# A change to a kernel

A Trainium2 kernel in raw Bass. Each change is traced through the code before it is run; then its result is given, and at the end why.

## The inputs

The reference program's inputs, by name, type and shape:

~~~text
x: float32 [6250, 64]
src: int32 [200000]
dst: int32 [200000]
edge_attr_32: float32 [200000, 32]
edge_weight: float32 [200000]
L0_gnn_pw1: float32 [64, 64]
L0_gnn_pb1: float32 [64]
L0_gnn_pw2: float32 [64, 64]
L0_gnn_pb2: float32 [64]
L0_gnn_fw1: float32 [64, 64]
L0_gnn_fb1: float32 [64]
L0_gnn_fw2: float32 [64, 64]
L0_gnn_fb2: float32 [64]
L0_gnn_cw1: float32 [128, 64]
L0_gnn_cb1: float32 [64]
L0_gnn_cw2: float32 [64, 1]
L0_gnn_cb2: float32 [1]
L0_gnn_ow1: float32 [64, 64]
L0_gnn_ob1: float32 [64]
L0_gnn_ow2: float32 [64, 64]
L0_gnn_ob2: float32 [64]
L1_gnn_W_m1: float32 [160, 80]
L1_gnn_b_m1: float32 [80]
L1_gnn_W_m2: float32 [80, 64]
L1_gnn_b_m2: float32 [64]
L1_gnn_W_c1: float32 [128, 96]
L1_gnn_b_c1: float32 [96]
L1_gnn_W_c2: float32 [96, 64]
L1_gnn_b_c2: float32 [64]
L2_gnn_W1: float32 [64, 64]
L2_gnn_b1: float32 [64]
L2_gnn_gamma1: float32 [64]
L2_gnn_beta1: float32 [64]
L2_gnn_W2: float32 [64, 64]
L2_gnn_b2: float32 [64]
L2_gnn_gamma2: float32 [64]
L2_gnn_beta2: float32 [64]
L3_gnn_W1_1: float32 [64, 64]
L3_gnn_W2_1: float32 [64, 64]
L3_gnn_W1_2: float32 [64, 64]
L3_gnn_W2_2: float32 [64, 64]
~~~

## The kernel

This version passes the check below. Parts that the changes do not touch are left out, as marked.

~~~python
from contextlib import ExitStack
import concourse.bass as bass
from concourse import mybir
F32 = mybir.dt.float32
I32 = mybir.dt.int32
BF16 = mybir.dt.bfloat16
F16 = mybir.dt.float16
ALU = mybir.AluOpType
ACT = mybir.ActivationFunctionType
AX = mybir.AxisListType.X
P = 128
N = 6250
E = 200000
D = 64
DE = 32
NT = -(-N // P)
NP = NT * P
WIN = 64
NW = NP + WIN
J = 4
GE = J * P
U = 4
NG = -(-E // (GE * U)) * U
# ... lines 24 to 27 left out
CH = 512
NCH = -(-NP // CH)
# ... lines 30 to 37 left out
class Plan:
    def __init__(self, dense, win, exact, tiles):
        self.dense, self.win, self.exact, self.tiles = dense, win, exact, tiles
        self.quarters = tiles // dense
        self.batch = 4 * dense
        self.width = NT * win
# ... lines 44 to 51 stand in the diff
    return bass.ds(start, size)
def bc(ap, shape):
    return ap.to_broadcast(shape)
class Memory:
    def __init__(self, nc, ctx):
        def sb(name, shape, dt=F32):
            return ctx.enter_context(nc.sbuf_tensor(name, shape, dt))
        self.big = sb("node_arrays", [P, 6 * NW])
        self.C, self.E, self.A, self.D, self.B, self.F = (self.big[:, k * NW:(k + 1) * NW] for k in range(6))
        self.CE, self.AD, self.DBF = self.big[:, 0:2 * NW], self.big[:, 2 * NW:4 * NW], self.big[:, 3 * NW:6 * NW]
# ... lines 62 to 64 left out
        self.dstrel = sb("target_in_window", [P, NG, J])
        self.nodeid = sb("window_node_ids", [WIN, NG])
        self.base_i = sb("window_base", [1, NG], I32)
        self.tile_i = sb("tile_window_base", [1, max(L2_PLAN.tiles, L3_PLAN.tiles)], I32)
        self.onehot = sb("onehot", [P, 2, J, WIN])
# ... lines 70 to 74 left out
        self.ident = sb("identity", [P, P])
# ... lines 76 to 84 left out
        self.ps = [ctx.enter_context(nc.psum_tensor(f"bank{k}", [P, CH], F32)) for k in range(8)]
        self.H = self.F[:, 0:NT * D].rearrange("p (t f) -> p t f", f=D)
        self.TAB = self.F[:, NW // 2:NW // 2 + NT * D].rearrange("p (t f) -> p t f", f=D)
    def carve(self, region, sizes):
        out, at = [], 0
# ... lines 90 to 102 left out
class Chain:
    def __init__(self, eng, sem):
        self.eng, self.sem, self.n = eng, sem, 0
    def __call__(self, ins):
        self.n += 1
        ins.then_inc(self.sem, 1)
        self.eng.wait_ge(self.sem, self.n)
class Stage:
    def __init__(self, nc, name):
        self.nc, self.name, self.all, self.kept = nc, name, [], []
        self.ctx = ExitStack()
    def sem(self, name):
        s = self.ctx.enter_context(self.nc.semaphore(f"{self.name}_{name}"))
        self.all.append(s)
        return s
# ... lines 118 to 121 left out
    def close(self):
        kept = sorted(s.num for s in self.kept)
        if kept:
            self.nc.gpsimd.dma_reset(range(kept[0], kept[-1] + 1))
        for s in self.all:
            self.nc.gpsimd.sem_clear(s)
        self.nc.all_engine_barrier()
        self.ctx.close()
def rows_of(table, cols):
    return table[0:NP, cols[0]:cols[1]].rearrange("(t p) f -> p t f", p=P)
def setup(nc, m, w, ins, dr):
    st = Stage(nc, "setup")
    loads, consts, idz, mins, sent, back, dve = (
        st.sem(n) for n in ("loads", "consts", "ident_zero", "mins", "sent", "back", "dve"))
    rows_in, zero_out = st.sem("rows_in"), st.sem("zero_out")
    per = NG // 98
    rows = m.A[0:98, 0:per * GE].bitcast(I32).rearrange("p (c e) -> p c e", e=GE)
# ... lines 139 to 141 left out
    T = NG * J // 98
# ... lines 143 to 147 left out
    far = m.C[0:1, 4096:4099]
# ... lines 149 to 219 left out
    def __init__(self, nc, m, st, scratch):
        self.nc, self.m, self.scratch = nc, m, scratch
        self.chain, self.var, self.std, self.h = (st.sem(n) for n in ("ln_dve", "ln_var", "ln_std", "ln_h"))
        self.turned, self.stored = st.sem("h_turned"), st.sem("hT_stored")
    def vector(self, v):
        nc, m = self.nc, self.m
        step = Chain(v, self.chain)
        mean, var, std, rstd = (m.stat[:, k, :] for k in range(4))
        scr = self.scratch[:, 0:NT * D].rearrange("p (t f) -> p t f", f=D)
        wide = [P, NT, D]
        step(nc.vector.tensor_reduce(out=mean, in_=m.x[:], axis=AX, op=ALU.add))
# ... lines 231 to 233 left out
        step(nc.vector.tensor_reduce(out=var, in_=scr, axis=AX, op=ALU.add))
# ... lines 235 to 260 left out
    step(nc.vector.scalar_tensor_tensor(out=x, in0=k, scalar=-TWO_PI_HI, in1=x, op0=ALU.mult, op1=ALU.add))
    step(nc.vector.scalar_tensor_tensor(out=x, in0=k, scalar=-TWO_PI_LO, in1=x, op0=ALU.mult, op1=ALU.add))
    return nc.vector.tensor_scalar(x, x, PI_BELOW, -PI_BELOW, ALU.min, ALU.max)
def load_windows(nc, m, sp, ins, dr, sem, n_sem):
    sp.dma_start(m.dstrel[:].bitcast(I32), ins["dst_t"].rearrange("p (g j) -> p g j", j=J)).then_inc(sem, 16)
    sp.dma_start(m.D[:, 0:NG], bc(dr["base_f"], [P, NG])).then_inc(sem, 16)
    sp.dma_start(m.base_i[:], dr["base_i"]).then_inc(sem, 16)
# ... lines 268 to 273 left out
    st = Stage(nc, name + "_win")
    landed, dve = st.sem("landed"), st.sem("dve")
    with nc.Block() as block:
        @block.sync
        def _(sp):
            load_windows(nc, m, sp, ins, dr, landed, 3)
            sp.wait_ge(landed, 48)
        @block.vector
        def _(v):
            step = Chain(v, dve)
            for z in zero:
                step(nc.vector.memset(z, 0.0))
            finish_windows(nc, m, v, step, landed)
# ... lines 287 to 289 left out
        st = Stage(nc, name)
        one_round(st)
        st.close()
        st = Stage(nc, name + "_shift")
# ... lines 294 to 306 left out
    def __init__(self, st, name):
        self.s = st.sem(name)
    def start(self, eng):
        eng.sem_inc(self.s, AHEAD)
    def done(self, eng, g, back=0):
# ... lines 312 to 316 left out
    def __init__(self, i, u, back, per=U, first=0):
        k = u - back
        self.q = i * per + k
        self.g = self.q + first if first else self.q
        self.u, self.b = k % U, k % 2
        self.turn = i * (per // U) + k // U
        self.first = first
# ... lines 324 to 327 left out
    def tiles(self, first=0, n=J):
# ... lines 329 to 340 left out
def gather_program(nc, m, pool, rows, table, idx_set, used, gathered, turns, groups=NG):
# ... lines 342 to 355 left out
def first_ids(nc, m, act, idx_set, first=0):
# ... lines 357 to 369 left out
    for k, source in enumerate(sources):
        last = nc.vector.tensor_copy(m.near[:, k, :], source[:, g.tiles(0, U * J)])
# ... lines 372 to 375 left out
    _, values = nc.values_load_multi_w_load_instructions(
        row[0:1, ds(first, n)], engines=[eng.engine], min_val=0, max_val=N,
        skip_runtime_bounds_check_because=IN_BOUNDS)
# ... lines 379 to 382 left out
    st = Stage(nc, "l0n")
    ln = Nodes(nc, m, st, m.D)
# ... lines 385 to 455 left out
        def _(sp):
            sp.wait_ge(nmd, 2 * NCH)
            sp.dma_start(rows_of(dr["tab0"], (2 * D, 3 * D)), ab3[:, :, 0:D]).then_inc(out, 16)
            sp.dma_start(rows_of(dr["tgt0"], (0, D)), ab3[:, :, D:P]).then_inc(out, 16)
            sp.wait_ge(trig, 1)
            sp.dma_start(rows_of(dr["tab0"], (0, 2 * D)), phn3).then_inc(out, 16)
            sp.wait_ge(out, 48)
    st.close()
def degree_weights(nc, m):
    st = Stage(nc, "dw")
    dve = st.sem("dve")
    rest = m.D[:, 0:NG * J]
    with nc.Block() as block:
        @block.vector
        def _(v):
            step = Chain(v, dve)
            step(nc.vector.memset(m.dw[:, :, 3:4], 1.0))
            step(nc.vector.tensor_copy(rest, m.ew[:]))
            for k in range(3):
                step(nc.vector.tensor_copy(m.dw[:, :, k], rest))
                step(nc.vector.tensor_tensor(rest, rest, m.dw[:, :, k], ALU.subtract))
    st.close()
def layer0_edges(nc, m, w, ins, dr, rounds):
    RW = 3 * D
    rows, trow, ot, win, relu, oh1 = m.carve(m.D, [(P, U * J, RW), (WIN, 2, GE), (WIN, 2, GE), (WIN, 2, D),
                                                   (P, J, D), (P, J * WIN)])
    trow = trow.bitcast(I32)
    oh1 = oh1.bitcast(BF16).rearrange("p (b j w) -> p b j w", b=2, j=J)
    degs = m.A[0:4, :]
    def one_round(st):
# ... lines 486 to 491 left out
        with nc.Block() as block:
            @block.sync
            def _(sp):
                with sp.Fori(0, TURNS) as i:
                    for u in range(U):
# ... lines 497 to 501 left out
                        sp.dma_start(win[:, b, :], dr["tgt0"][ds(base, WIN), :]).then_inc(win_in[b], 16)
            @block.gpsimd
            def _(pool):
                gather_program(nc, m, pool, rows, dr["tab0"], idx_set, seg, gathered, turns)
# ... lines 506 to 545 left out
            def _(v):
                for r in (ot_set, zs_set, ok_set, added):
                    r.start(v)
                def share(at):
# ... lines 550 to 575 left out
                    if g := at(1):
                        z_set.done(v, g.g)
                        zs_set.done(v, g.g, 1)
                        nc.vector.scalar_tensor_tensor(
                            out=relu, in0=m.ps[g.b][:, 0:J * D].rearrange("p (j f) -> p j f", f=D), scalar=0.0,
                            in1=bc(w["row_cw2"][:].unsqueeze(1), [P, J, D]), op0=ALU.max, op1=ALU.mult).then_inc(dve, 1)
                        v.wait_ge(dve, g.g + 1)
# ... lines 583 to 613 stand in the diff
            for c in range(NCH):
                lo, n = chunk(c)
                t, k = lo // P, n // P
# ... lines 617 to 622 stand in the diff
        @block.scalar
        def _(act):
            for c in range(NCH):
# ... lines 626 to 628 left out
                                     bias=w["fb2"][D:P, :]).then_inc(frd, 1)
# ... lines 630 to 635 stand in the diff
                lo, n = chunk(c)
# ... lines 637 to 655 left out
def layer1_nodes(nc, m, w, dr):
    st = Stage(nc, "l1n")
    ln = Nodes(nc, m, st, m.D)
# ... lines 659 to 662 left out
    with nc.Block() as block:
        @block.vector
        def _(v):
            ln.vector(v)
            for c, (t, k) in enumerate(cuts):
                v.wait_ge(tb, c + 1)
                nc.vector.tensor_tensor(tab[:, t:t + k, :],
                                        m.ps[2 + c % 2][:, 0:k * 2 * HM].rearrange("p (t f) -> p t f", f=2 * HM),
                                        bc(w["row_m1"][:].unsqueeze(1), [P, k, 2 * HM]), ALU.add).then_inc(tbd, 1)
        @block.scalar
        def _(act):
            ln.scalar(act)
        @block.tensor
        def _(pe):
            ln.tensor(pe)
            pe.wait_ge(ln.stored, NCH)
# ... lines 679 to 686 left out
        def _(sp):
            sp.wait_ge(tbd, len(cuts))
            sp.dma_start(rows_of(dr["tab1"], (0, HM)), tab[:, :, 0:HM]).then_inc(out, 16)
            sp.dma_start(rows_of(dr["tgt1"], (0, HM)), tab[:, :, HM:2 * HM]).then_inc(out, 16)
            sp.wait_ge(out, 32)
    st.close()
def source_digits(nc, m, step, n, hi, lo, digit):
    step(nc.vector.tensor_single_scalar(digit, m.src[:, 0:n], P.bit_length() - 1, op=ALU.arith_shift_right))
    step(nc.vector.tensor_copy(hi, digit))
    step(nc.vector.tensor_single_scalar(digit, m.src[:, 0:n], P - 1, op=ALU.bitwise_and))
    step(nc.vector.tensor_copy(lo, digit))
def layer1_edges(nc, m, w, ins, dr, rounds):
    K = WIN + DE
    rows, trow, left, right, m1, msg = m.carve(m.D, [
        (P, U * J, HM), (WIN, 2, GE), (K, 2, HM), (K, 2, GE), (HC, 2, GE), (P, 2, J, D)])
    trow = trow.bitcast(I32)
    n = NG * J
    hi, lo, digit = m.C[:, 0:n], m.C[:, n:2 * n], m.C[:, 2 * n:3 * n].bitcast(I32)
    st = Stage(nc, "l1s")
# ... lines 706 to 708 left out
        def _(v):
            step = Chain(v, dve)
            step(nc.vector.memset(m1, 1.0))
            for b in range(2):
                step(nc.vector.tensor_copy(left[WIN:K, b, :], w["w_e"][WIN:K, :]))
            source_digits(nc, m, step, n, hi, lo, digit)
    st.close()
    def one_round(st):
# ... lines 717 to 723 left out
        with nc.Block() as block:
# ... lines 725 to 736 left out
            def _(pool):
                gather_program(nc, m, pool, rows, dr["tab1"], idx_set, pre, gathered, turns)
# ... lines 739 to 792 left out
            def _(v):
                nc.vector.memset(m.hist, 0.0).then_inc(zeroed, 1)
# ... lines 795 to 819 left out
def layer1_out(nc, m, w, dr):
# ... lines 821 to 830 stand in the diff
                t, k = lo // P, n // P
                v.wait_ge(c2, c + 1)
                nc.vector.tensor_tensor(comb[:, t:t + k, :], m.ps[2 + c % 2][:, 0:k * D].rearrange("p (t f) -> p t f", f=D),
                                        bc(w["row_bc2"][:].unsqueeze(1), [P, k, D]), ALU.add).then_inc(c2d, 1)
            v.wait_ge(g, 1)
# ... lines 836 to 841 stand in the diff
                nc.scalar.activation(m.C[0:HC, lo:lo + n], m.ps[c % 2][0:HC, 0:n], ACT.Gelu,
                                     bias=w["b_c1"][:]).then_inc(c1d, 1)
            act.wait_ge(c2d, NCH)
# ... lines 845 to 862 left out
class DenseQuarter:
    def __init__(self, plan, i, u, back):
        k = u - back
        self.plan, self.k = plan, k
        self.q = i * (2 * U) + k
        self.batch = i * 2 + k // U
        self.half, self.r = (k // U) % 2, k % U
        self.i = i
    def tile(self, j):
        return self.i * (2 * U * self.plan.dense) + (self.k * self.plan.dense + j)
# ... lines 873 to 876 left out
class SumBuffers:
    def __init__(self, m, plan):
        n, cols = plan.tiles, plan.batch * plan.win
        if plan.exact:
            self.inc, self.rows, self.mark, self.row1, self.combo, self.hi, self.lo = m.carve(m.AD, [
                (P, 2, NT, cols), (P, U * J, D), (P, 2, plan.width), (P, 2, P), (P, n), (P, n), (P, n)])
# ... lines 883 to 890 stand in the diff
            self.mark = m.marks[:, 0:w2].rearrange("p (b c) -> p b c", b=2)
            self.row1 = m.marks[:, w2:w2 + 2 * P].rearrange("p (b c) -> p b c", b=2)
            self.lo = m.ew[:, 0:n]
# ... lines 894 to 900 stand in the diff
    step(nc.vector.tensor_scalar(tmp, rel, 0.0, None, ALU.is_ge))
    step(nc.vector.scalar_tensor_tensor(out=tmp, in0=rel, scalar=float(plan.win), in1=tmp, op0=ALU.is_lt, op1=ALU.mult))
# ... lines 903 to 942 stand in the diff
    out_rows = D if plan.exact else P
    def one_round(st):
# ... lines 945 to 947 left out
        oh, seg, added, marks, made, kept, product, summed = (Ring(st, n) for n in (
# ... lines 949 to 955 left out
        with nc.Block() as block:
            @block.gpsimd
            def _(pool):
                gather_program(nc, m, pool, buf.rows, dr["tab2"], idx_set, seg, gathered, turns, plan.groups)
# ... lines 960 to 977 left out
            def _(pe):
                for r in (seg, made, product):
                    r.start(pe)
                def share(gather, tiles):
                    new, old = tiles(0), tiles(U)
                    for j in range(dense):
# ... lines 984 to 989 left out
                        if old:
                            k = old.r * dense + j
                            out = m.ps[2 + old.half]
                            cols = plan.batch * win
# ... lines 994 to 1018 left out
            def _(v):
                for r in (oh, added, marks, summed):
                    r.start(v)
                def share(gather, tiles):
# ... lines 1023 to 1030 left out
                    for j in range(dense):
                        if new:
                            n, b, k = new.tile(j), new.mod(j, 2), new.r * dense + j
                            lo, combo, weight = (m.near_tiles[:, a, k:k + 1] for a in range(3))
# ... lines 1035 to 1056 left out
                    if g := gather(0):
                        seg.done(v, g.q, 2)
                        if weighted:
                            near_columns(nc, m, v, g, oh, near, m.dstrel[:].rearrange("p g j -> p (g j)"), m.ew)
                            for j in range(J):
                                target, weight = (m.near[:, a, g.u * J + j:g.u * J + j + 1] for a in range(2))
# ... lines 1063 to 1076 left out
    def shift(step):
        n = plan.tiles
        late = m.dstrel[:, plan.first:NG, :]
        step(nc.vector.tensor_scalar(late, late, float(-WIN), None, ALU.add))
        step(nc.vector.tensor_scalar(buf.rel[:, 0:n], buf.rel[:, 0:n], float(-plan.win), None, ALU.add))
        step(nc.vector.tensor_scalar(m.base_i[:], m.base_i[:], float(WIN), float(N), ALU.add, ALU.min))
        step(nc.vector.tensor_scalar(m.tile_i[:, 0:n], m.tile_i[:, 0:n], float(plan.win), float(N), ALU.add, ALU.min))
# ... lines 1084 to 1106 stand in the diff
        def _(v):
# ... lines 1108 to 1160 stand in the diff
    mean, v_, sd, scale = (col[0:D, k:k + 1] for k in range(4))
    parts = m.F[0:D, NW // 2:NW // 2 + N // 50]
    in_parts = lambda ap: ap[:, 0:N].rearrange("p (a b) -> p a b", b=50)
    b, gamma, beta = w[f"b_g{conv}"], w[f"gamma{conv}"], w[f"beta{conv}"]
    with nc.Block() as block:
# ... lines 1166 to 1173 stand in the diff
            step(nc.vector.tensor_scalar(mean, mean, 1.0 / N, None, ALU.mult))
# ... lines 1175 to 1178 left out
            nc.vector.tensor_scalar(v_, v_, 1.0 / N, EPS, ALU.mult, ALU.add).then_inc(var, 1)
            v.wait_ge(std, 1)
# ... lines 1181 to 1185 left out
            else:
                v.sem_inc(done, 1)
                for c in range(NCH):
                    lo, n = chunk(c)
                    t, k = lo // P, n // P
                    v.wait_ge(turned, c + 1)
                    nc.vector.tensor_tensor(m.H[:, t:t + k, :], m.H[:, t:t + k, :],
                                            m.ps[c % 2][:, 0:k * D].rearrange("p (t f) -> p t f", f=D),
                                            ALU.add).then_inc(stored, 1)
                v.wait_ge(stored, NCH)
# ... lines 1196 to 1198 left out
        def _(act):
            act.wait_ge(var, 1)
            nc.scalar.activation(sd, v_, ACT.Sqrt).then_inc(std, 1)
        @block.tensor
        def _(pe):
            if conv == 1:
                pe.wait_ge(done, 1)
# ... lines 1206 to 1325 stand in the diff
def store_x(m, sp, out_dram, out):
    full = N // P
    sp.dma_start(out_dram[0:full * P, :].rearrange("(t p) f -> p t f", p=P), m.x[:, 0:full, :]).then_inc(out, 16)
    sp.dma_start(out_dram[full * P:N, :], m.x[0:N - full * P, full, :]).then_inc(out, 16)
    sp.wait_ge(out, 32)
def gnn_kernel(nc, a, out, stop=None):
    with ExitStack() as ctx:
        m = Memory(nc, ctx)
        m.gathered = [ctx.enter_context(nc.semaphore(f"gathered{u}")) for u in range(U)]
        m.rounds = ctx.enter_context(nc.sbuf_tensor("rounds", [1, 3], I32))
        m.hist = ctx.enter_context(nc.sbuf_tensor("source_counts", [WIN, P], F32))[:]
        m.dw = m.F[:, 0:2 * NG * J].bitcast(BF16).rearrange("p (t k) -> p t k", k=4)
        w, loads = {}, []
        def weight(name, shape, *parts):
            t = ctx.enter_context(nc.sbuf_tensor("w_" + name, shape, F32))
            w[name] = t
            for where, what in parts:
                loads.append((t[where], what))
# ... lines 1344 to 1348 left out
        al, top, bot = s(None), s(0, D), s(D, P)
        left, right = (al, s(0, D)), (al, s(D, P))
# ... lines 1351 to 1372 left out
        weight("w_c1b", [D, HC], ((al, al), a["L1_gnn_W_c1"][D:2 * D, :]))
# ... lines 1374 to 1393 stand in the diff
        with nc.Block() as block:
            @block.vector
            def _(v):
                step = Chain(v, dve)
                step(nc.vector.memset(w["row_ab"][:], 0.0))
                step(nc.vector.memset(w["row_m1"][:], 0.0))
                step(nc.vector.memset(w["w_m2"][:], 0.0))
        st.close()
        rounds, rounds2, rounds3 = setup(nc, m, w, ins, dr)
        st = Stage(nc, "turns")
# ... lines 1404 to 1406 left out
            def _(v):
                step = Chain(v, dve)
                step(nc.vector.tensor_scalar(w["b_ph"][0:D, :], w["b_ph"][0:D, :], PI / 2, None, ALU.add))
                step(nc.vector.tensor_scalar(w["b_ph"][D:P, :], w["b_ph"][D:P, :], PI, None, ALU.add))
                step(nc.vector.tensor_scalar(w["row_ph"][:, D:P], w["row_ph"][:, D:P], PI / 2, None, ALU.add))
# ... lines 1412 to 1419 left out
                def _(sp):
                    store_x(m, sp, out, o)
            st.close()
            return True
        layer0_nodes(nc, m, w, dr)
# ... lines 1425 to 1432 stand in the diff
        first_windows(nc, m, ins, dr, "l1", [m.E])
        layer1_edges(nc, m, w, ins, dr, rounds)
        layer1_out(nc, m, w, dr)
# ... lines 1436 to 1452 stand in the diff
    import concourse.bacc as bacc
# ... lines 1454 to 1456 left out
    tiles = lambda v: np.ascontiguousarray(v.reshape(NG * J, P).T)
# ... lines 1458 to 1460 left out
    ea = np.pad(a.pop("edge_attr_32"), ((0, pad), (0, 0)))
# ... lines 1462 to 1469 stand in the diff
    for name, v in a.items():
# ... lines 1471 to 1476 left out
~~~

## The check

Each version is built for the chip and then run in the instruction-level simulator with its race detector on. The run must end, and the outputs must be finite and agree with the reference within bounds. A version can fail by a data race, a semaphore race, a deadlock, NaN or inf, wrong values, a read of memory that it has not written, or a refusal by the build. The simulator fills memory that was never written with NaN and refuses most reads of bytes that still belong to an earlier tile. The race detector takes semaphore waits and drains, with what follows from them, as order. Queue order serves between TensorE's matmuls and transposes, except in the row-tile case below; on another engine it does not order a compute instruction's write after an earlier compute instruction's read, whatever the distance. It also counts as data races, when nothing orders them, two engines on one PSUM bank and 32-partition quadrant, reads included; two matmuls from different row tiles of one tiling mode into one bank and quadrant; and two Pool instructions in which different Q7 cores both read or both write the same 16 partitions, the cores being counted from each operand's start partition. A wait on an engine's compute instruction covers its earlier compute instructions. Most reads of SBUF or PSUM bytes last written under another tensor's name are refused, padding included.

## Change 1, to the kernel above

~~~diff
--- before.py
+++ after.py
@@ -44,8 +44,8 @@
         self.first = tiles // J
         self.groups = -(-E // GE) - self.first
         assert tiles % self.batch == 0 and tiles % J == 0 and self.width <= CH
-L2_PLAN = Plan(dense=3, win=7, exact=True, tiles=672)
-L3_PLAN = Plan(dense=6, win=10, exact=False, tiles=936)
+L2_PLAN = Plan(dense=3, win=6, exact=True, tiles=672)
+L3_PLAN = Plan(dense=6, win=8, exact=False, tiles=936)
 def chunk(c):
     return c * CH, min(CH, NP - c * CH)
 def ds(start, size):
@@ -583,31 +583,51 @@
                         zs_set.inc(nc.vector.tensor_reduce(out=m.zsum[:, g.b, :], in_=relu, axis=AX, op=ALU.add))
                 slots(v, share)
     edge_rounds(nc, m, rounds, "l0e", one_round)
-def spread_degrees(nc, m, w):
-    st = Stage(nc, "deg")
-    pr, prd = st.sem("product"), st.sem("product_read")
-    with nc.Block() as block:
-        @block.tensor
-        def _(pe):
-            for c in range(NCH):
-                lo, n = chunk(c)
-                if c >= 2:
-                    pe.wait_ge(prd, c - 1)
-                nc.tensor.matmul(m.ps[c % 2][:, 0:n], w["spread"][:], m.A[0:4, lo:lo + n],
-                                 start=True, stop=True).then_inc(pr, 1)
-        @block.scalar
-        def _(act):
-            for c in range(NCH):
-                lo, n = chunk(c)
-                act.wait_ge(pr, c + 1)
-                nc.scalar.copy(m.B[:, lo:lo + n], m.ps[c % 2][:, 0:n]).then_inc(prd, 1)
-    st.close()
-def layer0_out(nc, m, w):
+class Roots:
+    def __init__(self, nc, m, st, dr, parts):
+        self.nc, self.m, self.dr, self.parts = nc, m, dr, parts
+        self.moved, self.chain, self.degree, self.root, self.inverse = (
+            st.sem("deg_" + n) for n in ("moved", "dve", "degree", "root", "inverse"))
+        self.d = m.onehot[0:NT].rearrange("t b j w -> t (b j w)").rearrange("t (k p) -> t k p", k=4)
+        self.values = self.d[:, 2:4, :] if parts else m.hist[0:NT, :]
+        self.rows = self.dr["roots"][0:2, :] if parts else self.dr["roots"][2:3, :]
+    def sync_in(self, sp):
+        sp.dma_start(self.dr["degs"], self.m.A[0:4, 0:NP]).then_inc(self.moved, 16)
+        sp.wait_ge(self.moved, 16)
+        sp.dma_start(self.d, self.dr["degs"].rearrange("k (t p) -> t k p", p=P)).then_inc(self.moved, 16)
+    def vector(self, v):
+        nc, step = self.nc, Chain(v, self.chain)
+        if self.parts:
+            v.wait_ge(self.moved, 32)
+            d = self.d
+            step(nc.vector.tensor_tensor(d[:, 0, :], d[:, 0, :], d[:, 1, :], ALU.add))
+            step(nc.vector.tensor_tensor(d[:, 2, :], d[:, 0, :], d[:, 2, :], ALU.add))
+            step(nc.vector.tensor_scalar(d[:, 2, :], d[:, 2, :], 1.0, None, ALU.add))
+            nc.vector.tensor_scalar(d[:, 3, :], d[:, 3, :], 1.0, None, ALU.max).then_inc(self.degree, 1)
+        else:
+            nc.vector.tensor_scalar(self.values, self.values, 1.0, None, ALU.max).then_inc(self.degree, 1)
+        v.wait_ge(self.root, 1)
+        nc.vector.reciprocal(self.values, self.values).then_inc(self.inverse, 1)
+    def scalar(self, act):
+        act.wait_ge(self.degree, 1)
+        self.nc.scalar.activation(self.values, self.values, ACT.Sqrt).then_inc(self.root, 1)
+    def sync_out(self, sp):
+        sp.wait_ge(self.inverse, 1)
+        so_far = 32 if self.parts else 0
+        to = self.rows.rearrange("k (t p) -> t k p", p=P)
+        sp.dma_start(to, self.values if self.parts else self.values.unsqueeze(1)).then_inc(self.moved, 16)
+        sp.wait_ge(self.moved, so_far + 16)
+def layer0_out(nc, m, w, dr):
     st = Stage(nc, "l0o")
     mul, fr, frd, o1, o1d, o2, o2d, dve = (
         st.sem(n) for n in ("mul", "freq", "freq_read", "o1", "o1_read", "o2", "o2_read", "dve"))
     O1 = m.D
+    roots = Roots(nc, m, st, dr, parts=True)
     with nc.Block() as block:
+        @block.sync
+        def _(sp):
+            roots.sync_in(sp)
+            roots.sync_out(sp)
         @block.vector
         def _(v):
             nc.vector.tensor_tensor(m.E[:, 0:NP], m.E[:, 0:NP], m.C[:, 0:NP], ALU.mult).then_inc(mul, 1)
@@ -617,6 +637,8 @@
                 v.wait_ge(o2, c + 1)
                 nc.vector.tensor_tensor(m.H[:, t:t + k, :], m.ps[4 + c % 2][:, 0:k * D].rearrange("p (t f) -> p t f", f=D),
                                         bc(w["row_ob2"][:].unsqueeze(1), [P, k, D]), ALU.add).then_inc(o2d, 1)
+                if c == NCH // 2:
+                    roots.vector(v)
             v.wait_ge(o2d, NCH)
             nc.vector.tensor_tensor(m.x[:], m.x[:], m.H, ALU.add).then_inc(dve, 1)
             v.wait_ge(dve, 1)
@@ -630,6 +652,8 @@
                 act.wait_ge(o1, c + 1)
                 nc.scalar.activation(O1[0:D, lo:lo + n], m.ps[2 + c % 2][0:D, 0:n], ACT.Relu,
                                      bias=w["ob1"][:]).then_inc(o1d, 1)
+                if c == NCH // 2 + 1:
+                    roots.scalar(act)
         @block.tensor
         def _(pe):
             for c in range(NCH):
@@ -821,10 +845,17 @@
     st = Stage(nc, "l1o")
     c1, c1d, c2, c2d, g, dve = (st.sem(n) for n in ("c1", "c1_read", "c2", "c2_read", "gelu", "dve"))
     comb = m.D[:, 0:NT * D].rearrange("p (t f) -> p t f", f=D)
+    roots, ahead = Roots(nc, m, st, dr, parts=False), st.sem("ahead")
     with nc.Block() as block:
+        @block.sync
+        def _(sp):
+            sp.dma_start(m.B[0:D, 0:NP], bc(dr["roots"][0:1, :], [D, NP])).then_inc(ahead, 16)
+            roots.sync_out(sp)
+            sp.wait_ge(ahead, 16)
         @block.vector
         def _(v):
             step = Chain(v, dve)
+            roots.vector(v)
             step(nc.vector.tensor_tensor(m.x[:], m.x[:], m.H, ALU.add))
             for c in range(NCH):
                 lo, n = chunk(c)
@@ -836,6 +867,7 @@
             step(nc.vector.tensor_tensor(m.x[:], m.x[:], comb, ALU.add))
         @block.scalar
         def _(act):
+            roots.scalar(act)
             for c in range(NCH):
                 lo, n = chunk(c)
                 act.wait_ge(c1, c + 1)
@@ -883,8 +915,9 @@
             self.table = m.TAB
             self.iota = m.iota
         else:
-            self.table, self.inc, self.rows, self.combo = m.carve(m.DBF, [
-                (P, NT, 3 * D // 2), (P, NT, cols), (P, U * J, D), (P, n)])
+            self.combo = m.F[:, NW - n:]
+            self.table, self.inc, self.rows = m.carve(m.DBF[:, 0:3 * NW - n], [
+                (P, NT, 3 * D // 2), (P, NT, cols), (P, U * J, D)])
             self.table = self.table.bitcast(BF16)
             self.inc = self.inc.bitcast(BF16).rearrange("p t (b c) -> p b t c", b=2)
             w2 = 2 * plan.width
@@ -894,7 +927,8 @@
             self.hi = m.ew[:, n:n + n // 2].bitcast(F16)
             self.iota = m.iota16
         self.scratch = self.combo
-        self.tmp = m.E[:, 2048:2048 + n]
+        self.far = m.A if plan.exact else m.E
+        self.tmp = self.far[:, 2048:2048 + n]
         self.rel = m.dstrel[:].rearrange("p g j -> p (g j)")
 def tile_combinations(nc, m, plan, buf, step, tmp):
     rel = buf.rel[:, 0:plan.tiles]
@@ -903,40 +937,29 @@
     step(nc.vector.scalar_tensor_tensor(out=buf.combo, in0=rel, scalar=1.0, in1=buf.hi, op0=ALU.add, op1=ALU.add))
     step(nc.vector.tensor_tensor(buf.combo, buf.combo, tmp, ALU.mult))
     step(nc.vector.tensor_scalar(buf.combo, buf.combo, -1.0, None, ALU.add))
-def sum_windows(nc, m, ins, dr, name, plan):
-    st = Stage(nc, name + "_win")
-    landed, dve = st.sem("landed"), st.sem("dve")
-    buf, n = SumBuffers(m, plan), plan.tiles
-    group_base, tile_base = m.E[:, 0:NG], m.E[:, 1024:1024 + n]
-    with nc.Block() as block:
-        @block.sync
-        def _(sp):
-            sp.dma_start(m.dstrel[:].bitcast(I32), ins["dst_t"].rearrange("p (g j) -> p g j", j=J)).then_inc(landed, 16)
-            sp.dma_start(group_base, bc(dr["base_f"], [P, NG])).then_inc(landed, 16)
-            sp.dma_start(m.base_i[:], dr["base_i"]).then_inc(landed, 16)
-            sp.dma_start(tile_base, bc(dr["tbase_f"][:, 0:n], [P, n])).then_inc(landed, 16)
-            sp.dma_start(m.tile_i[:, 0:n], dr["tbase_i"][:, 0:n]).then_inc(landed, 16)
-            sp.wait_ge(landed, 80)
-        @block.vector
-        def _(v):
-            step = Chain(v, dve)
-            if not plan.exact:
-                for k in range(3):
-                    part = buf.table[:, :, k * D:(k + 1) * D]
-                    step(nc.vector.tensor_copy(part, m.TAB))
-                    if k < 2:
-                        step(nc.vector.tensor_tensor(m.TAB, m.TAB, part, ALU.subtract))
-            source_digits(nc, m, step, n, buf.hi, buf.lo, buf.scratch.bitcast(I32))
-            step(nc.vector.tensor_scalar(buf.hi, buf.hi, float(plan.win), None, ALU.mult))
-            v.wait_ge(landed, 80)
-            step(nc.vector.tensor_copy(m.dstrel[:], m.dstrel[:].bitcast(I32)))
-            late = m.dstrel[:, plan.first:NG, :]
-            step(nc.vector.tensor_tensor(late, late, bc(group_base[:, plan.first:NG].unsqueeze(2),
-                                                        [P, NG - plan.first, J]), ALU.subtract))
-            step(nc.vector.tensor_tensor(buf.rel[:, 0:n], buf.rel[:, 0:n], tile_base, ALU.subtract))
-            tile_combinations(nc, m, plan, buf, step, buf.tmp)
-            step(nc.vector.memset(m.E, 0.0))
-    st.close()
+class SumWindows:
+    def __init__(self, nc, m, st, ins, dr, plan):
+        self.nc, self.m, self.ins, self.dr, self.plan = nc, m, ins, dr, plan
+        self.landed = st.sem("windows_landed")
+        self.buf = SumBuffers(m, plan)
+        self.group_base, self.tile_base = self.buf.far[:, 0:NG], self.buf.far[:, 1024:1024 + plan.tiles]
+    def sync(self, sp):
+        m, dr, n = self.m, self.dr, self.plan.tiles
+        for to, what in ((m.dstrel[:].bitcast(I32), self.ins["dst_t"].rearrange("p (g j) -> p g j", j=J)),
+                         (self.group_base, bc(dr["base_f"], [P, NG])), (m.base_i[:], dr["base_i"]),
+                         (self.tile_base, bc(dr["tbase_f"][:, 0:n], [P, n])), (m.tile_i[:, 0:n], dr["tbase_i"][:, 0:n])):
+            sp.dma_start(to, what).then_inc(self.landed, 16)
+    def vector(self, v, step):
+        nc, m, buf, plan, n = self.nc, self.m, self.buf, self.plan, self.plan.tiles
+        source_digits(nc, m, step, n, buf.hi, buf.lo, buf.scratch.bitcast(I32))
+        step(nc.vector.tensor_scalar(buf.hi, buf.hi, float(plan.win), None, ALU.mult))
+        v.wait_ge(self.landed, 80)
+        step(nc.vector.tensor_copy(m.dstrel[:], m.dstrel[:].bitcast(I32)))
+        late = m.dstrel[:, plan.first:NG, :]
+        step(nc.vector.tensor_tensor(late, late, bc(self.group_base[:, plan.first:NG].unsqueeze(2),
+                                                    [P, NG - plan.first, J]), ALU.subtract))
+        step(nc.vector.tensor_tensor(buf.rel[:, 0:n], buf.rel[:, 0:n], self.tile_base, ALU.subtract))
+        tile_combinations(nc, m, plan, buf, step, buf.tmp)
 def sum_sources(nc, m, dr, rounds, name, plan):
     buf = SumBuffers(m, plan)
     weighted, win, dense, width = plan.exact, plan.win, plan.dense, plan.width
@@ -1084,23 +1107,28 @@
         rows = buf.rows.rearrange("p a b -> p (a b)")
         tile_combinations(nc, m, plan, buf, step, rows[:, 0:n])
     edge_rounds(nc, m, rounds, name, one_round, shift)
-def turn_to_nodes(nc, m, pe, src_region, bank0, turned, stored):
+def turn_chunk(nc, m, pe, source, bank0, c, ready, turned, stored):
+    lo, n = chunk(c)
+    if ready:
+        pe.wait_ge(ready, c + 1)
+    if c >= 2:
+        pe.wait_ge(stored, c - 1)
+    for j in range(n // P):
+        last = nc.tensor.transpose(m.ps[bank0 + c % 2][:, j * D:(j + 1) * D],
+                                   source[0:D, lo + j * P:lo + (j + 1) * P], m.ident[0:D, 0:D])
+    last.then_inc(turned, 1)
+def turn_to_nodes(nc, m, pe, source, bank0, turned, stored):
     for c in range(NCH):
-        lo, n = chunk(c)
-        if c >= 2:
-            pe.wait_ge(stored, c - 1)
-        for j in range(n // P):
-            last = nc.tensor.transpose(m.ps[bank0 + c % 2][:, j * D:(j + 1) * D],
-                                       src_region[0:D, lo + j * P:lo + (j + 1) * P], m.ident[0:D, 0:D])
-        last.then_inc(turned, 1)
-def layer2_in(nc, m, w, dr, conv):
+        turn_chunk(nc, m, pe, source, bank0, c, None, turned, stored)
+def layer2_in(nc, m, w, ins, dr, conv):
     st = Stage(nc, f"l2n{conv}")
     first = conv == 0
     ln = Nodes(nc, m, st, m.D) if first else None
-    dve, rt, dg, us, zt, ztd, zn, znd, out = (
-        st.sem(n) for n in ("dve", "root", "deg", "u_set", "zt", "zt_read", "zn", "zn_read", "out"))
-    dinv, deg = m.B[0:D, 0:NP], m.B[0:D, 0:NP]
-    U_, Z = m.D[0:D, 0:NP], m.C[0:D, 0:NP]
+    windows = SumWindows(nc, m, st, ins, dr, L2_PLAN)
+    dve, us, zt, ztd, zn, znd, out = (
+        st.sem(n) for n in ("dve", "u_set", "zt", "zt_read", "zn", "zn_read", "out"))
+    dinv = m.B[0:D, 0:NP]
+    U_ = m.C[0:D, 0:NP]
     W_ = w[f"w_g{conv}"]
     with nc.Block() as block:
         @block.vector
@@ -1108,53 +1136,50 @@
             step = Chain(v, dve)
             if first:
                 ln.vector(v)
-                nc.vector.tensor_scalar(deg, deg, 1.0, None, ALU.add).then_inc(dg, 1)
-                v.wait_ge(rt, 1)
-                step(nc.vector.reciprocal(dinv, dinv))
                 v.wait_ge(ln.stored, NCH)
             nc.vector.tensor_tensor(U_, m.A[0:D, 0:NP], dinv, ALU.mult).then_inc(us, 1)
-            for c in range(NCH):
-                lo, n = chunk(c)
-                t, k = lo // P, n // P
-                v.wait_ge(zn, c + 1)
-                nc.vector.tensor_copy(m.TAB[:, t:t + k, :], m.ps[4 + c % 2][:, 0:k * D].rearrange(
-                    "p (t f) -> p t f", f=D)).then_inc(znd, 1)
+            v.wait_ge(us, 1)
+            step(nc.vector.memset(m.E[0:D, NP:NW], 0.0))
+            windows.vector(v, step)
         @block.scalar
         def _(act):
             if first:
                 ln.scalar(act)
-                act.wait_ge(dg, 1)
-                nc.scalar.activation(dinv, deg, ACT.Sqrt).then_inc(rt, 1)
             for c in range(NCH):
                 lo, n = chunk(c)
+                t, k = lo // P, n // P
                 act.wait_ge(zt, c + 1)
-                nc.scalar.copy(Z[:, lo:lo + n], m.ps[2 + c % 2][0:D, 0:n]).then_inc(ztd, 1)
+                nc.scalar.copy(m.E[0:D, lo:lo + n], m.ps[2 + c % 2][0:D, 0:n]).then_inc(ztd, 1)
+                act.wait_ge(zn, c + 1)
+                nc.scalar.copy(m.TAB[:, t:t + k, :], m.ps[4 + c % 2][:, 0:k * D].rearrange(
+                    "p (t f) -> p t f", f=D)).then_inc(znd, 1)
         @block.tensor
         def _(pe):
-            if first:
-                ln.tensor(pe)
-            pe.wait_ge(us, 1)
-            for c in range(NCH):
+            def product(c):
                 lo, n = chunk(c)
                 if c >= 2:
                     pe.wait_ge(ztd, c - 1)
                 nc.tensor.matmul(m.ps[2 + c % 2][0:D, 0:n], W_[:], U_[:, lo:lo + n], start=True, stop=True).then_inc(zt, 1)
-                if c >= 2:
-                    pe.wait_ge(znd, c - 1)
-                for j in range(n // P):
-                    last = nc.tensor.matmul(m.ps[4 + c % 2][:, j * D:(j + 1) * D], U_[:, lo + j * P:lo + (j + 1) * P],
-                                            W_[:], start=True, stop=True)
-                last.then_inc(zn, 1)
+            if first:
+                ln.tensor(pe)
+            pe.wait_ge(us, 1)
+            product(0)
+            for c in range(NCH):
+                if c + 1 < NCH:
+                    product(c + 1)
+                turn_chunk(nc, m, pe, m.E, 4, c, ztd, zn, znd)
         @block.sync
         def _(sp):
+            sp.wait_ge(us, 1)
+            windows.sync(sp)
             sp.wait_ge(znd, NCH)
             sp.dma_start(rows_of(dr["tab2"], (0, D)), m.TAB).then_inc(out, 16)
             sp.wait_ge(out, 16)
     st.close()
 def layer2_out(nc, m, w, dr, conv):
     st = Stage(nc, f"l2o{conv}")
-    dve, var, std, done, turned, stored, out = (
-        st.sem(n) for n in ("dve", "var", "std", "done", "turned", "stored", "out"))
+    dve, scaled, var, std, done, turned, stored, ahead = (
+        st.sem(n) for n in ("dve", "scaled", "var", "std", "done", "turned", "stored", "ahead"))
     col = m.col
     Eo = m.E[0:D, 0:NP]
     sq = m.D[0:D, 0:NP]
@@ -1166,8 +1191,8 @@
         @block.vector
         def _(v):
             step = Chain(v, dve)
-            step(nc.vector.tensor_tensor(Eo, Eo, m.C[0:D, 0:NP], ALU.add))
-            step(nc.vector.tensor_tensor(Eo, Eo, m.B[0:D, 0:NP], ALU.mult))
+            nc.vector.tensor_tensor(Eo, Eo, m.B[0:D, 0:NP], ALU.mult).then_inc(scaled, 1)
+            v.wait_ge(scaled, 1)
             step(nc.vector.tensor_scalar(Eo, Eo, b[:], None, ALU.add))
             step(nc.vector.tensor_reduce(out=parts, in_=in_parts(Eo), axis=AX, op=ALU.add))
             step(nc.vector.tensor_reduce(out=mean, in_=parts, axis=AX, op=ALU.add))
@@ -1206,120 +1231,130 @@
                 turn_to_nodes(nc, m, pe, m.A, 0, turned, stored)
         @block.sync
         def _(sp):
-            if conv == 0:
-                sp.dma_start(dr["degout"].rearrange("a (t p) -> (a t) p", p=P), m.hist[0:NT, :]).then_inc(out, 16)
-                sp.wait_ge(out, 16)
+            if conv == 1:
+                sp.dma_start(m.C[:, 0:NP], bc(dr["roots"][1:2, :], [P, NP])).then_inc(ahead, 16)
+                sp.wait_ge(scaled, 1)
+                sp.dma_start(m.B[0:D, 0:NP], bc(dr["roots"][2:3, :], [D, NP])).then_inc(ahead, 16)
+                sp.wait_ge(ahead, 32)
     st.close()
-def layer3_in(nc, m, w, dr, conv):
+def layer3_in(nc, m, w, ins, dr, conv):
     st = Stage(nc, f"l3n{conv}")
     first = conv == 0
     ln = Nodes(nc, m, st, m.D) if first else None
-    dve, rt, dg, us, turned, stored, out, degs = (
-        st.sem(n) for n in ("dve", "root", "deg", "u_set", "turned", "stored", "out", "degs_in"))
-    U_ = m.D[0:D, 0:NP]
-    both = (m.B[0:D, 0:NP], m.C[0:D, 0:NP])[:2 if first else 1]
+    windows = SumWindows(nc, m, st, ins, dr, L3_PLAN)
+    dve, us, turned, stored, out = (st.sem(n) for n in ("dve", "u_set", "turned", "stored", "out"))
+    U_, table, rest = m.B[0:D, 0:NP], m.H, m.B[:, 0:NT * D].rearrange("p (t f) -> p t f", f=D)
     with nc.Block() as block:
         @block.vector
         def _(v):
             step = Chain(v, dve)
             if first:
                 ln.vector(v)
-            v.wait_ge(degs, 16 * len(both))
-            for r in both:
-                nc.vector.tensor_scalar(r, r, 1.0, None, ALU.max).then_inc(dg, 1)
-            v.wait_ge(rt, len(both))
-            for r in both:
-                step(nc.vector.reciprocal(r, r))
-            if first:
                 v.wait_ge(ln.stored, NCH)
-            nc.vector.tensor_tensor(U_, m.A[0:D, 0:NP], m.B[0:D, 0:NP], ALU.mult).then_inc(us, 1)
-            for c in range(NCH):
-                lo, n = chunk(c)
-                t, k = lo // P, n // P
-                v.wait_ge(turned, c + 1)
-                nc.vector.tensor_copy(m.TAB[:, t:t + k, :], m.ps[4 + c % 2][:, 0:k * D].rearrange(
-                    "p (t f) -> p t f", f=D)).then_inc(stored, 1)
+            nc.vector.tensor_tensor(U_, m.A[0:D, 0:NP], U_, ALU.mult).then_inc(us, 1)
+            windows.vector(v, step)
+            step(nc.vector.memset(m.E, 0.0))
+            v.wait_ge(stored, NCH)
+            left = table
+            for k in range(3):
+                part = windows.buf.table[:, :, k * D:(k + 1) * D]
+                step(nc.vector.tensor_copy(part, left))
+                if k < 2:
+                    step(nc.vector.tensor_tensor(rest, left, part, ALU.subtract))
+                    left = rest
         @block.scalar
         def _(act):
             if first:
                 ln.scalar(act)
-            act.wait_ge(dg, len(both))
-            for r in both:
-                nc.scalar.activation(r, r, ACT.Sqrt).then_inc(rt, 1)
+            for c in range(NCH):
+                lo, n = chunk(c)
+                t, k = lo // P, n // P
+                act.wait_ge(turned, c + 1)
+                nc.scalar.copy(table[:, t:t + k, :], m.ps[4 + c % 2][:, 0:k * D].rearrange(
+                    "p (t f) -> p t f", f=D)).then_inc(stored, 1)
         @block.tensor
         def _(pe):
             if first:
                 ln.tensor(pe)
             pe.wait_ge(us, 1)
-            turn_to_nodes(nc, m, pe, m.D, 4, turned, stored)
+            turn_to_nodes(nc, m, pe, m.B, 4, turned, stored)
         @block.sync
         def _(sp):
+            windows.sync(sp)
             if first:
-                sp.dma_start(m.C[0:D, 0:NP], m.B[D:P, 0:NP]).then_inc(degs, 16)
-            sp.dma_start(m.B[0:D, 0:NP], bc(dr["degout"], [D, NP])).then_inc(degs, 16)
+                sp.wait_ge(ln.stored, NCH)
+                sp.dma_start(m.A[D:P, 0:NP], m.A[0:D, 0:NP]).then_inc(out, 16)
             sp.wait_ge(stored, NCH)
-            sp.dma_start(rows_of(dr["tab2"], (0, D)), m.TAB).then_inc(out, 16)
-            sp.wait_ge(out, 16)
+            sp.dma_start(rows_of(dr["tab2"], (0, D)), table).then_inc(out, 16)
+            sp.wait_ge(out, 32 if first else 16)
     st.close()
-def layer3_out(nc, m, w, conv, out_dram):
+def layer3_out(nc, m, w, dr, conv, out_dram):
     st = Stage(nc, f"l3o{conv}")
-    dve, ready, pr, prd, out, fold, folded = (
-        st.sem(n) for n in ("dve", "ready", "product", "product_read", "out", "fold", "folded"))
-    A, Eo, M = m.A[0:D, 0:NP], m.E[0:D, 0:NP], m.D[0:D, 0:NP]
-    w1, w2 = w[f"w_n1{conv}"], w[f"w_n2{conv}"]
-    full = N // P
+    ready, pr, prd, out, fold, folded, ahead = (
+        st.sem(n) for n in ("ready", "product", "product_read", "out", "fold", "folded", "ahead"))
+    both = m.D
+    w12 = w[f"w_n{conv}"]
     with nc.Block() as block:
         @block.vector
         def _(v):
-            step = Chain(v, dve)
-            for c in range(NCH):
+            def left_and_right(c):
                 lo, n = chunk(c)
+                at = slice(lo, lo + n)
                 v.wait_ge(fold, c + 1)
-                nc.vector.tensor_tensor(Eo[:, lo:lo + n], m.ps[4 + c % 2][0:D, 0:n], m.C[0:D, lo:lo + n],
-                                        ALU.mult).then_inc(folded, 1)
-            v.wait_ge(folded, NCH)
-            step(nc.vector.tensor_tensor(M, Eo, A, ALU.mult))
-            nc.vector.tensor_tensor(Eo, Eo, A, ALU.add).then_inc(ready, 1)
-            if conv == 1:
-                for c in range(NCH):
-                    lo, n = chunk(c)
-                    t, k = lo // P, n // P
-                    v.wait_ge(pr, c + 1)
-                    nc.vector.tensor_tensor(m.x[:, t:t + k, :], m.x[:, t:t + k, :],
-                                            m.ps[c % 2][:, 0:k * D].rearrange("p (t f) -> p t f", f=D),
-                                            ALU.add).then_inc(prd, 1)
+                nc.vector.tensor_tensor(m.E[:, at], m.ps[4 + c % 2][:, 0:n], m.C[:, at], ALU.mult).then_inc(folded, 1)
+                v.wait_ge(folded, c + 1)
+                nc.vector.tensor_tensor(both[0:D, at], m.E[0:D, at], m.A[0:D, at], ALU.add)
+                nc.vector.tensor_tensor(both[D:P, at], m.E[D:P, at], m.A[D:P, at], ALU.mult).then_inc(ready, 1)
+            def add_to_x(c):
+                lo, n = chunk(c)
+                t, k = lo // P, n // P
+                v.wait_ge(pr, c + 1)
+                nc.vector.tensor_tensor(m.x[:, t:t + k, :], m.x[:, t:t + k, :],
+                                        m.ps[c % 2][:, 0:k * D].rearrange("p (t f) -> p t f", f=D),
+                                        ALU.add).then_inc(prd, 1)
+            left_and_right(0)
+            for c in range(1, NCH + 1):
+                if c < NCH:
+                    left_and_right(c)
+                if conv == 1:
+                    add_to_x(c - 1)
         @block.scalar
         def _(act):
             if conv == 0:
                 for c in range(NCH):
                     lo, n = chunk(c)
                     act.wait_ge(pr, c + 1)
-                    nc.scalar.activation(m.A[0:D, lo:lo + n], m.ps[c % 2][0:D, 0:n], ACT.Relu).then_inc(prd, 1)
+                    nc.scalar.activation(m.A[:, lo:lo + n], m.ps[c % 2][:, 0:n], ACT.Relu).then_inc(prd, 1)
         @block.tensor
         def _(pe):
-            for c in range(NCH):
+            def add_halves(c):
                 lo, n = chunk(c)
                 if c >= 2:
                     pe.wait_ge(folded, c - 1)
-                nc.tensor.matmul(m.ps[4 + c % 2][0:D, 0:n], w["fold"][:], m.E[:, lo:lo + n],
+                nc.tensor.matmul(m.ps[4 + c % 2][:, 0:n], w["fold"][:], m.E[:, lo:lo + n],
                                  start=True, stop=True).then_inc(fold, 1)
-            pe.wait_ge(ready, 1)
+            add_halves(0)
+            add_halves(1)
             for c in range(NCH):
                 lo, n = chunk(c)
+                pe.wait_ge(ready, c + 1)
                 if c >= 2:
                     pe.wait_ge(prd, c - 1)
                 if conv == 0:
-                    nc.tensor.matmul(m.ps[c % 2][0:D, 0:n], w1[:], Eo[:, lo:lo + n], start=True, stop=False)
-                    last = nc.tensor.matmul(m.ps[c % 2][0:D, 0:n], w2[:], M[:, lo:lo + n], start=False, stop=True)
+                    last = nc.tensor.matmul(m.ps[c % 2][:, 0:n], w12[:], both[:, lo:lo + n], start=True, stop=True)
                 else:
                     for j in range(n // P):
-                        at, to = slice(lo + j * P, lo + (j + 1) * P), m.ps[c % 2][:, j * D:(j + 1) * D]
-                        nc.tensor.matmul(to, Eo[:, at], w1[:], start=True, stop=False)
-                        last = nc.tensor.matmul(to, M[:, at], w2[:], start=False, stop=True)
+                        last = nc.tensor.matmul(m.ps[c % 2][:, j * D:(j + 1) * D], both[:, lo + j * P:lo + (j + 1) * P],
+                                                w12[:, 0:D], start=True, stop=True)
                 last.then_inc(pr, 1)
+                if c + 2 < NCH:
+                    add_halves(c + 2)
         @block.sync
         def _(sp):
-            if conv == 1:
+            if conv == 0:
+                sp.dma_start(m.B[0:D, 0:NP], bc(dr["roots"][2:3, :], [D, NP])).then_inc(ahead, 16)
+                sp.wait_ge(ahead, 16)
+            else:
                 sp.wait_ge(prd, NCH)
                 store_x(m, sp, out_dram, out)
     st.close()
@@ -1374,20 +1409,19 @@
         weight("b_c1", [HC, 1], ((al, al), col(a["L1_gnn_b_c1"])))
         weight("w_c2", [HC, D], ((al, al), a["L1_gnn_W_c2"]))
         weight("row_bc2", [P, D], ((al, al), row(a["L1_gnn_b_c2"], P)))
-        weight("spread", [4, P], ((al, al), a["spread"]))
-        weight("fold", [P, D], ((al, al), a["fold"]))
+        weight("fold", [P, P], ((al, al), a["fold"]))
         for k in range(2):
             weight(f"w_g{k}", [D, D], ((al, al), a[f"L2_gnn_W{k + 1}"]))
             weight(f"b_g{k}", [D, 1], ((al, al), col(a[f"L2_gnn_b{k + 1}"])))
             weight(f"gamma{k}", [D, 1], ((al, al), col(a[f"L2_gnn_gamma{k + 1}"])))
             weight(f"beta{k}", [D, 1], ((al, al), col(a[f"L2_gnn_beta{k + 1}"])))
-            weight(f"w_n1{k}", [D, D], ((al, al), a[f"L3_gnn_W1_{k + 1}"]))
-            weight(f"w_n2{k}", [D, D], ((al, al), a[f"L3_gnn_W2_{k + 1}"]))
+            weight(f"w_n{k}", [P, P], *(((half, cols), a[f"L3_gnn_W{h}_{k + 1}"])
+                                        for h, half in ((1, top), (2, bot)) for cols in (s(0, D), s(D, P))))
         dr = {name: nc.dram_tensor(name, shape, dt, kind="Internal").ap() for name, shape, dt in (
             ("tab0", [NP, 3 * D], F32), ("tgt0", [NW, D], F32), ("tab1", [NP, HM], F32), ("tgt1", [NW, HM], F32),
             ("tab2", [NP, D], F32), ("base_f", [1, NG], F32), ("base_i", [1, NG], I32), ("reach", [1, NG], F32),
             ("tbase_f", [1, NG * J], F32), ("tbase_i", [1, NG * J], I32), ("treach", [1, NG * J], F32),
-            ("degout", [1, NP], F32))}
+            ("degs", [4, NP], F32), ("roots", [3, NP], F32))}
         ins = dict(a, loads=loads)
         st = Stage(nc, "zero")
         dve = st.sem("dve")
@@ -1425,8 +1459,7 @@
         first_windows(nc, m, ins, dr, "l0", [m.E, m.A[0:4, :]])
         degree_weights(nc, m)
         layer0_edges(nc, m, w, ins, dr, rounds)
-        layer0_out(nc, m, w)
-        spread_degrees(nc, m, w)
+        layer0_out(nc, m, w, dr)
         if stopped(0):
             return
         layer1_nodes(nc, m, w, dr)
@@ -1436,17 +1469,15 @@
         if stopped(1):
             return
         for conv in range(2):
-            layer2_in(nc, m, w, dr, conv)
-            sum_windows(nc, m, ins, dr, f"l2{conv}", L2_PLAN)
+            layer2_in(nc, m, w, ins, dr, conv)
             sum_sources(nc, m, dr, rounds2, f"l2e{conv}", L2_PLAN)
             layer2_out(nc, m, w, dr, conv)
         if stopped(2):
             return
         for conv in range(2):
-            layer3_in(nc, m, w, dr, conv)
-            sum_windows(nc, m, ins, dr, f"l3{conv}", L3_PLAN)
+            layer3_in(nc, m, w, ins, dr, conv)
             sum_sources(nc, m, dr, rounds3, f"l3e{conv}", L3_PLAN)
-            layer3_out(nc, m, w, conv, out)
+            layer3_out(nc, m, w, dr, conv, out)
 STOP = None
 def kernel(**inputs):
     import numpy as np
@@ -1462,8 +1493,7 @@
     a["x"] = np.pad(a["x"], ((0, NP - N), (0, 0)))
     a["src_t"], a["dst_t"], a["ew_t"] = tiles(src), tiles(dst), tiles(ew)
     a["dst_rows"] = np.ascontiguousarray(dst.reshape(NG, GE))
-    a["spread"] = np.repeat(np.array([[1, 0], [1, 0], [1, 0], [0, 1]], np.float32), D, axis=1)
-    a["fold"] = np.tile(np.eye(D, dtype=np.float32), (2, 1))
+    a["fold"] = np.tile(np.eye(D, dtype=np.float32), (2, 2))
     a["ea_T"] = np.ascontiguousarray(ea.T)
     nc = bacc.Bacc("TRN2", target_bir_lowering=False, num_devices=1)
     arrays, aps = {}, {}
~~~

### Trace

1. Hunks in order.
 - Plans: `win` goes 7 to 6 and 10 to 8.
 - `spread_degrees` is removed. `Roots` is added, moving `m.A[0:4]` through DRAM `degs` into `m.onehot[0:49]`, with sums, Sqrt and reciprocal, then to DRAM `roots`.
 - `layer0_out` gains a sync block and calls at c = 6 (vector) and after c = 7 (scalar).
 - `layer1_out` loads `m.B[0:D]` and treats `m.hist`.
 - `SumBuffers`: `combo` sits at the tail of F for L3; `far` is A or E.
 - `sum_windows` becomes `SumWindows`, run inside `layer2_in` and `layer3_in`.
 - `turn_chunk` is split out. `layer2_in` leaves Z in E and transposes it on PE.
 - `layer2_out` drops the add of C and loads C and B.
 - `layer3_in` splits its table from H through B.
 - `layer3_out` runs per chunk on 128 partitions with `w12` and a [P, P] `fold`.

2. Constants: NT = 49, NP = 6272, NW = 6336, NG = 392, NCH = 13 (the last chunk has 128 columns). L2 carve on AD: inc 2*49*72 = 7056, rows 1024, mark 588, row1 256, three times 672 = 2016. That is 10940 of 12672. L3 carve: table 4704, inc 49*192 = 9408, rows 1024, or 15136 of 19008 - 936 = 18072. Width is 294 and 392, both at most CH. The carves fit. The setup lines that use `win` for the reach are left out.

3. `Roots` in layer 0. `sync_in` copies A[0:4] out, waits for 16, loads d, and the vector side waits for 32. Is A[0:4] intact during this stage? The old `spread_degrees` read it after `layer0_out`, so the stage's retained lines leave those rows alone. Shape: 2*4*64 = 512 = 4*128, so d is [49, 4, 128]. The sums of rows 0, 1 and 2 plus 1, and row 3 with max 1, match the old spread matrix. `degree` is on the last DVE instruction and covers the earlier ones; ACT's Sqrt follows; `root` precedes the reciprocal; `inverse` precedes the DMA. `moved` goes 16, 32, 48, each rise ordered after the previous wait.

4. Can the calls in `layer0_out` deadlock? DVE stops after its c = 6 add, so o2d reaches 7. ACT reaches `roots.scalar` after c = 7, needing o1 at 8. PE's chunk 7 needs at most o2d of 6 or 7 from a two-bank ring; 7 is there. The PE loop is left out, but the printed banks `4 + c % 2` give this distance. DVE then resumes and supplies o2d 8. There is no cycle on the printed lines.

5. `layer1_out`. DVE does max on `hist` and waits for `root`; ACT starts with `roots.scalar`, needing only `degree`. `m.B[0:D]` is loaded from `roots[0:1]`, a row finished in layer 0 (wait 48). Is B in use in layer 1? The old version held degrees in B from before layer 1 until layer 2, so no. `hist` is 64 rows and the first 49 are used, through `m.hist[0:NT, :]`.

6. `layer2_in`. U goes to C. `us` is waited by DVE, PE and SP, so the window DMAs into `far` = A come after A's only later reader. DVE's `hi`, `lo` and `combo` lie past inc, rows, mark and row1: offset 8924, which is D column 2588. D was the normalisation's scratch, and `ln.stored` is waited on before. ACT writes E[0:D, 0:NP] while DVE's memset covers columns NP to NW, disjoint.

7. PE order there: product(0), product(1), turn 0 (ztd 1), product(2) (ztd 1), turn 1 (ztd 2), product(3) (ztd 2), turn 2 (ztd 3, znd 1). ACT copies Z chunk 0, waits for zn 1, copies TAB, then goes to chunk 1. At the end product(12) waits ztd 11, and turn 12 waits ztd 13 and znd 11. Each wait is met by a step already issued. Banks 2, 3, 4 and 5 are rewritten only after the copy of two chunks earlier.

8. Is E complete for the sum? Z is now the starting value, so (sum + Z) * dinv equals the old result. Rows D to P are not zeroed, but `out_rows = D` for the exact plan. The lines that add into E are left out. Window columns above NP are zeroed on rows 0:D.

9. `layer2_out`. B is reloaded after `scaled`, and C was last read by PE in the earlier stage. `ahead` sums two DMAs and is waited at 32. C gets `roots[1]` on 128 partitions, which the wider layer 3 needs.

10. `layer3_in`. Window DMAs go to E at once; E's last use was in a closed stage. U overwrites B in place from A and B. `combo` is F 5400 to 6336, while H is F 0 to 3136: disjoint from ACT's stores. `rest` overwrites B; PE reads B in the transposes. `v.wait_ge(stored, NCH)` follows all PE transposes through ACT, so that write is ordered. The table in D 0 to 4704 comes after `ln.stored`. On conv 0 the copy A[0:D] to A[D:P] waits `ln.stored`, and DVE only reads A meanwhile. `out` reaches 32 in total. The memset of E follows chained reads.

11. Queue order does not protect a DVE write after its own read. In `layer3_in` the first multiply is not waited, but what follows touches E, F, ew, dstrel; B comes only after `stored`, which descends from `us`. This gap closes.

12. `layer3_out`. fold = eye tiled 2x2 gives the sum of both halves on both halves; E = that times C. `folded` is waited before the two writes into `both`, and `ready` on the second covers the first. Inputs E[D:P] and A[D:P] start at the same partition. Chunk 0: fold 1, folded 1, ready 1, product 0. add_halves(2) waits folded 1; product 2 waits ready 3 and prd 1. On conv 1 DVE does left_and_right(1), add_to_x(0), up to add_to_x(12) at c = 13; PE chunk 12 waits prd 11, from add_to_x(10) at trip 11. No cycle. On conv 0 ACT writes A's chunk after pr, which follows DVE's read through ready.

13. `w12` has W1 in rows 0 to 63 and W2 below, repeated in both column halves, so conv 0 writes h twice over 128 rows, what conv 1's A[D:P] needs. Conv 1 uses columns 0 to D. B is reloaded with `roots[2]` on conv 0, after U, `rest` and inc overwrote it. The reloads match each use.

14. No fault was found. The riskiest new access is `rest` written over B while PE transposes B, closed by `v.wait_ge(stored, NCH)`. What remains is in unseen lines: the reach in setup and the accumulation into E. The forecast is a pass.

Verdict before the run: it passes the check (chance of passing: 80 in 100).

### Result

The version passed the check.

## Why change 1 passed

A near version failed with a data race:

~~~text
RaceCondition: Single-core race (core 0)
WRITE(node_arrays) without proper synchronization with prior op READ(node_arrays) which is DVE instruction #13490, but this WRITE is only synchronized with DVE instructions through #13486.
Prior Instruction I-10877 : DVE TensorCopy wait:S[l3n0_dve]>=3 out=[dt.float32@edge_weights_set:[[1568, 128], [1, 936]]] in=[dt.int32@node_arrays_set+34144:[[38016, 128], [1, 936]]]  update:S[l3n0_dve]++1
Current Instruction I-10960 : ACT TensorCopy wait:S[l3n0_turned]>=10 out=[dt.float32@node_arrays_set+33984:[[38016, 128], [1, 256]]] in=[dt.float32@bank5_set:[[512, 128], [1, 256]]]  update:S[l3n0_stored]++1
~~~

From that version to this one:

~~~diff
--- before.py
+++ after.py
@@ -916,6 +916,7 @@
             self.iota = m.iota
         else:
-            self.table, self.inc, self.rows, self.combo = m.carve(m.DBF, [
-                (P, NT, 3 * D // 2), (P, NT, cols), (P, U * J, D), (P, n)])
+            self.combo = m.F[:, NW - n:]
+            self.table, self.inc, self.rows = m.carve(m.DBF[:, 0:3 * NW - n], [
+                (P, NT, 3 * D // 2), (P, NT, cols), (P, U * J, D)])
             self.table = self.table.bitcast(BF16)
             self.inc = self.inc.bitcast(BF16).rearrange("p t (b c) -> p b t c", b=2)
~~~

The easiest break is in `layer3_in`. ACT fills `table = m.H` while DVE is still using the combo buffer as integer scratch in `windows.vector`. ACT waits only for `turned`, which descends from `us`, and `us` covers no DVE work after the first multiply. Only separate addresses keep the two apart.

In the near version the carve puts combo after 4704 + 9408 + 1024 = 15136 columns of DBF. DBF starts at 3 * 6336 = 19008, so combo starts at 34144, the address in the message. H covers 31680 to 34816. ACT's chunk 9 writes 33984 to 34240, so it shares 34144 to 34240 with DVE's `step(nc.vector.tensor_copy(lo, digit))`, instruction #13490. The order stops at #13486, likely the U multiply, since #13490 is the fourth `source_digits` step after it.

`self.combo = m.F[:, NW - n:]` moves combo to 37080 to 38016, clear of H. The limit `3 * NW - n` keeps the carve below it. `inc` and `rows` still overlap H, but are used only by `sum_sources`, after this stage has closed.

The deciding rule comes from the check and the message: a write on one engine needs a semaphore path after another engine's read.

On a chip. No chip run of this version is shown, and a pass in the simulator leaves that open.

The trace in hindsight. The forecast was right. Step 10 decided it: "`combo` is F 5400 to 6336, while H is F 0 to 3136" is exactly what the near version lacked, and it recounts correctly. Step 14 ranked the `rest` write over B as the riskiest access, although the combo placement was the one that broke nearby; the `rest` wait does hold.

The other counts hold: 10940 and 15136 columns, `ztd` and `znd` at 13 and 11 for the last turn, and `prd` 11 from `add_to_x(10)`.

Steps 4 and 8 leaned on left-out lines (the PE loop of `layer0_out`, the accumulation into E), and step 2 left the setup reach open. The pass settles these for the simulator.

To carry over. When setup work moves into a stage where another engine is writing, compare the absolute column ranges of its scratch with that engine's output for every carved buffer. A semaphore raised before the scratch work orders none of it.
